# A change to a kernel

A Trainium2 kernel in raw Bass. Each change is traced through the code before it is run; then its result is given, and at the end why.

## The inputs

The reference program's inputs, by name, type and shape:

~~~text
x: float32 [50000, 128]
src: int32 [12500]
dst: int32 [12500]
edge_type_4: int32 [12500]
L0_gnn_W1_0: float32 [128, 128]
L0_gnn_W1_1: float32 [128, 128]
L0_gnn_b1: float32 [128]
L0_gnn_W2_0: float32 [128, 128]
L0_gnn_W2_1: float32 [128, 128]
L0_gnn_b2: float32 [128]
L1_gnn_W_msg: float32 [128, 128]
L1_gnn_b_msg: float32 [128]
L1_gnn_w_ih: float32 [384, 128]
L1_gnn_w_hh: float32 [384, 128]
L1_gnn_b_ih: float32 [384]
L1_gnn_b_hh: float32 [384]
L1_gnn_ln_gamma: float32 [128]
L1_gnn_ln_beta: float32 [128]
L2_gnn_W_rel: float32 [4, 128, 128]
L2_gnn_film_rel: float32 [4, 128, 256]
L2_gnn_h_bias: float32 [128]
L2_gnn_loop_w: float32 [128, 128]
L3_gnn_W_neigh: float32 [128, 128]
L3_gnn_b_neigh: float32 [128]
L3_gnn_W_self: float32 [128, 128]
L3_gnn_b_self: float32 [128]
~~~

## The kernel

This version passes the check below. Parts that the changes do not touch are left out, as marked.

~~~python
# ... lines 1 to 4 stand in the diff
F16 = mybir.dt.float16
BF16 = mybir.dt.bfloat16
I32 = mybir.dt.int32
ALU = mybir.AluOpType
ACT = mybir.ActivationFunctionType
P = 128
TPB = 4
BLK = P * TPB
LN_EPS = 1e-5
FAR = 1 << 22
NREL = 4
def cdiv(a, b):
    return -(-a // b)
def pipeline(eng, count, steps, depth):
    most = max(lag for lag, _ in steps)
    assert most <= depth
    def position(i):
        for lag, fn in steps:
            b = i - lag
            if 0 <= b < count:
                fn(b, b % depth, b // depth)
    peeled = 2 * depth
    end = (count - 1) // depth * depth
    if end <= peeled:
        for i in range(count + most):
            position(i)
        return
    for i in range(peeled):
        position(i)
    with eng.Fori(peeled // depth, end // depth) as n:
        for k in range(depth):
            for lag, fn in steps:
                fn(n * depth + (k - lag), (k - lag) % depth, n + (k - lag) // depth)
    for i in range(end, count + most):
        position(i)
def reused(b, slots):
    return not isinstance(b, int) or b >= slots
class Bench:
# ... lines 43 to 55 left out
    def sem(self, name):
        self.used.append(self.nc.alloc_semaphore(f"{self.name}_{name}"))
# ... lines 58 to 60 left out
    def settle(self, eng):
        eng.sem_inc(self.settled, 1)
# ... lines 63 to 71 left out
def block_rows(table, b, slots, tail=None):
    rows = table[bass.ds(b * BLK, BLK), :] if tail is None else table[bass.ds(b * BLK, tail * TPB), :]
    return rows.rearrange("(t p) d -> p t d", t=TPB) if slots else rows.rearrange("(p t) d -> p t d", t=TPB)
class Norm:
# ... lines 76 to 89 left out
    def statistics(self, nc, dve, x, b, u):
# ... lines 91 to 104 left out
    def inverse(self, nc, pool, minus_half, b, u):
# ... lines 106 to 109 left out
    def apply(self, nc, act, out, x, b, u, function=ACT.Relu):
        act.wait_ge(self.rstd_ready, b + 1)
        for t in range(TPB):
            last = nc.scalar.activation(out[:, t], x[:, t], function, bias=self.shift[:, u, t:t + 1],
                                        scale=self.rstd[:, u, t:t + 1])
# ... lines 115 to 137 left out
def row_stage(nc, name, c, blocks, slots, source, out, *, gather=None, mend=None, keep=None, norm=True, extra=None,
              sums=None, update=None, message=None, message_scale=None, message_bias=None, message_out=None,
              bias=None, relu=False, tail_in=None, tail_out=None, scatter=None):
    D = 6
    residual = extra is not None or (norm and not relu)
    with Bench(nc, name) as w:
# ... lines 144 to 165 left out
        hT_read = w.sem("hT_ready")
# ... lines 167 to 174 left out
        kept = w.sems("kept", D)
# ... lines 176 to 180 left out
        def input_ready(eng, u, r):
            if loads:
                eng.wait_ge(loaded[u], 16 * loads * (r + 1))
                if eng is engines.get("sync"):
                    w.settle(eng)
            if fetch is not None:
                fetch.arrived(eng, u, r)
        def slot_free(eng, b, u, r):
            if reused(b, D):
# ... lines 190 to 197 left out
                if keep is not None:
                    eng.wait_ge(kept[u], 16 * r)
        ahead = 2 if fetch is not None else 0
        @blk.sync
        def _(sp):
            engines["sync"] = sp
            def load(b, u, r):
# ... lines 205 to 207 left out
                if gather is None:
                    if tail_in is not None and isinstance(b, int) and b == blocks - 1:
                        sp.dma_start(x[0:tail_in, u], block_rows(source, b, slots, tail_in)).then_inc(loaded[u], 16)
                    else:
                        sp.dma_start(x[:, u], block_rows(source, b, slots)).then_inc(loaded[u], 16)
                if extra is not None:
                    if tail_in is not None and isinstance(b, int) and b == blocks - 1:
                        sp.dma_start(xr[0:tail_in, u], block_rows(extra, b, slots, tail_in)).then_inc(loaded[u], 16)
                    else:
                        sp.dma_start(xr[:, u], block_rows(extra, b, slots)).then_inc(loaded[u], 16)
                if sums is not None:
                    sp.dma_start(window[:, u], sums[bass.ds(b * BLK, BLK + 2 * P), :].rearrange(
                        "(t p) d -> p t d", p=P)).then_inc(loaded[u], 16)
                    sp.dma_start(same[:, u].rearrange("p t w e -> p t (w e)"),
                                 c.same_dram[bass.ds(b * BLK, BLK), :].rearrange(
                                     "(t p) d -> p t d", p=P)).then_inc(loaded[u], 16)
            def store(b, u, r):
                if update is not None and scatter is None:
                    sp.wait_ge(y_ready, b + 1)
                    w.settle(sp)
                    if tail_out is not None and isinstance(b, int) and b == blocks - 1:
                        sp.dma_start(block_rows(out, b, slots, tail_out), y[0:tail_out, u]).then_inc(y_stored[u], 16)
                    else:
                        sp.dma_start(block_rows(out, b, slots), y[:, u]).then_inc(y_stored[u], 16)
                if message is not None:
                    sp.wait_ge(msg_ready, b + 1)
                    w.settle(sp)
                    sp.dma_start(block_rows(message_out[P:, :], b, True), msg[:, u]).then_inc(msg_stored[u], 16)
                if keep is not None:
# ... lines 237 to 243 stand in the diff
                    sp.wait_ge(y_stored[u], 16 * n)
                    w.settle(sp)
                if message is not None:
                    sp.wait_ge(msg_stored[u], 16 * n)
                    w.settle(sp)
                if keep is not None:
                    sp.wait_ge(kept[u], 16 * n)
                    w.settle(sp)
        @blk.gpsimd
        def _(pool):
            if scatter is not None:
                spread = pool.value_load(c.spread[0:1, 0:1])
            def bring(b, u, r):
                if gather is not None:
                    slot_free(pool, b, u, r)
                else:
                    pool.wait_ge(loaded[u], 16 * loads * (r + 1))
                fetch.issue(nc, pool, x[:, u], b, u, r)
            def inverse(b, u, r):
                ln.inverse(nc, pool, c.minus_half, b, u)
# ... lines 264 to 270 stand in the diff
                nc.gpsimd.tensor_copy(si[:, u], scatter[:, bass.ds(b * TPB, TPB)]).then_inc(scat, 1)
                pool.wait_ge(scat, b + 1)
                w.settle(pool)
                pool.wait_ge(y_ready, b + 1)
                w.settle(pool)
                for t in range(TPB):
                    nc.gpsimd.indirect_dma_start(
# ... lines 278 to 284 stand in the diff
            if fetch is not None:
                steps.append((0, bring))
            if norm:
                steps.append((ahead, inverse))
# ... lines 289 to 296 stand in the diff
                    pool.wait_ge(y_stored[u], 64 * cdiv(blocks - u, D))
        @blk.vector
        def _(dve):
            def statistics(b, u, r):
                input_ready(dve, u, r)
                ln.statistics(nc, dve, x[:, u], b, u)
            def finish(b, u, r):
                dve.wait_ge(multiplied, b + 1)
                if update is not None:
                    if reused(b, D):
                        dve.wait_ge(y_stored[u], (64 if scatter is not None else 16) * r)
                    if early_bias:
                        dve.wait_ge(biased, b + 1)
                    elif relu:
                        nc.vector.tensor_tensor(tmp[:, u], tiles(p_y[u % 2][:, :]), over_tiles(bias), ALU.add).then_inc(linked, 1)
                    else:
                        nc.vector.tensor_tensor(tmp[:, u], tiles(p_y[u % 2][:, :]), xr[:, u], ALU.add).then_inc(linked, 1)
                    if not early_bias:
                        dve.wait_ge(linked, b + 1)
                    if early_bias:
                        op = nc.vector.tensor_tensor(y[:, u], tiles(p_y[u % 2][:, :]), tmp[:, u], ALU.add)
                    elif relu and residual:
                        op = nc.vector.scalar_tensor_tensor(flat(y[:, u]), flat(tmp[:, u]), 0.0, flat(xr[:, u]), ALU.max, ALU.add)
                    elif relu:
                        op = nc.vector.tensor_scalar(flat(y[:, u]), flat(tmp[:, u]), 0.0, None, ALU.max)
                    else:
                        op = nc.vector.tensor_tensor(y[:, u], tmp[:, u], over_tiles(bias), ALU.add)
                    op.then_inc(y_ready, 1)
                if message is not None and message_bias is not None:
                    if reused(b, D):
# ... lines 327 to 335 stand in the diff
                if norm:
# ... lines 337 to 342 stand in the diff
            def multiply(b, u, r):
                pe.wait_ge(hT_read, b + 1)
                if reused(b, 2):
                    if update is not None:
                        pe.wait_ge(y_ready, b - 1)
                    if message is not None:
                        pe.wait_ge(msg_ready, b - 1)
                if sums is not None:
                    pe.wait_ge(loaded[u], 16 * loads * (r + 1))
                for t in range(TPB):
                    left = hT[:, u, t * P:(t + 1) * P]
                    if update is not None:
                        to = p_y[u % 2][:, t * P:(t + 1) * P]
                        if sums is not None:
                            for v in range(3):
                                nc.tensor.matmul(to, same[:, u, t, v], window[:, u, t + v], start=(v == 0), stop=False)
                        last = nc.tensor.matmul(to, left, update, start=(sums is None), stop=True)
# ... lines 360 to 366 stand in the diff
                act.wait_ge(turned, b + 1)
                nc.scalar.activation(hT[:, u], p_t[u % 2][:, :], ACT.Copy).then_inc(hT_read, 1)
            def send(b, u, r):
                act.wait_ge(multiplied, b + 1)
                if reused(b, D):
                    act.wait_ge(msg_stored[u], 16 * r)
                if message_scale is not None:
                    for t in range(TPB):
                        last = nc.scalar.activation(msg[:, u, t], p_m[u % 2][:, t * P:(t + 1) * P], ACT.Copy,
                                                    scale=message_scale[:, bass.ds(b * TPB + t, 1)])
                else:
                    last = nc.scalar.activation(flat(msg[:, u]), p_m[u % 2][:, :], ACT.Copy)
                last.then_inc(msg_ready, 1)
            def apply(b, u, r):
                input_ready(act, u, r)
# ... lines 382 to 389 stand in the diff
def mean_stage(nc, name, c, blocks, slots, source, weight, total):
    D = 4
    with Bench(nc, name) as w:
        x = w.sb("x", [P, D, TPB, P])
        h = w.sb("h", [P, D, TPB, P])
        wt = w.sb("wt", [P, D, TPB])
        acc = w.ps("acc")
        ln = Norm(w, "ln", D)
        loaded = w.sems("loaded", D)
        h_ready = w.sem("h_ready")
        w_ready = w.sem("w_ready")
        multiplied = w.sem("multiplied")
        blk = w.block()
        @blk.sync
        def _(sp):
            def load(b, u, r):
                if reused(b, D):
                    sp.wait_ge(h_ready, b - D + 1)
                    w.settle(sp)
                sp.dma_start(x[:, u], block_rows(source, b, slots)).then_inc(loaded[u], 16)
            pipeline(nc.sync, blocks, [(0, load)], D)
        @blk.gpsimd
        def _(pool):
            def inverse(b, u, r):
                ln.inverse(nc, pool, c.minus_half, b, u)
            pipeline(nc.gpsimd, blocks, [(0, inverse)], D)
        @blk.vector
        def _(dve):
            def statistics(b, u, r):
                dve.wait_ge(loaded[u], 16 * (r + 1))
                ln.statistics(nc, dve, x[:, u], b, u)
            def weigh(b, u, r):
                if reused(b, D):
                    dve.wait_ge(multiplied, b - D + 1)
                nc.vector.tensor_scalar(wt[:, u], weight[:, bass.ds(b * TPB, TPB)], 1.0, None, ALU.mult).then_inc(w_ready, 1)
            pipeline(nc.vector, blocks, [(0, statistics), (0, weigh)], D)
        @blk.scalar
        def _(act):
            def rectify(b, u, r):
                if reused(b, D):
                    act.wait_ge(multiplied, b - D + 1)
                ln.apply(nc, act, h[:, u], x[:, u], b, u).then_inc(h_ready, 1)
            pipeline(nc.scalar, blocks, [(1, rectify)], D)
            act.wait_ge(multiplied, blocks)
            nc.scalar.activation(total, acc[:, 0:1], ACT.Copy)
        @blk.tensor
        def _(pe):
            def add(b, u, r):
                pe.wait_ge(h_ready, b + 1)
                pe.wait_ge(w_ready, b + 1)
                for t in range(TPB):
                    first = isinstance(b, int) and b == 0 and t == 0
                    end = isinstance(b, int) and b == blocks - 1 and t == TPB - 1
                    last = nc.tensor.matmul(acc[:, 0:1], h[:, u, t], wt[:, u, t:t + 1], start=first, stop=end)
# ... lines 444 to 450 stand in the diff
        hn = w.sb("hn", [P, H, TPB, P])
        hT = w.sb("hT", [P, H, BLK])
        rT = w.sb("rT", [P, 2, BLK])
        zT = w.sb("zT", [P, 2, BLK])
        uT = w.sb("uT", [P, 2, BLK])
        nT = w.sb("nT", [P, 2, BLK])
        dT = w.sb("dT", [P, 2, BLK])
        eT = w.sb("eT", [P, 2, BLK])
        sT = w.sb("sT", [P, 2, BLK])
        yn = w.sb("yn", [P, 2, TPB, P])
        yg = w.sb("yg", [P, 2, TPB, P])
        y = w.sb("y", [P, 2, TPB, P])
        if message is not None:
            msg = w.sb("msg", [P, H, TPB, P])
            p_m = w.ps("p_m")
        if sums is not None:
            window = w.sb("window", [P, H, TPB + 2, P])
            same = w.sb("same", [P, H, TPB, 3, P])
            tT = w.sb("tT", [P, 2, BLK])
            tR = w.sb("tR", [P, D, BLK])
            vT = w.sb("vT", [P, 2, BLK])
            yt = w.sb("yt", [P, 2, TPB, P])
# ... lines 473 to 482 left out
        loaded_sums = w.sems("loaded_sums", H)
        names = ("norm_ready", "turned", "hT_ready", "gates", "sig", "u_ready", "n_ready", "d_ready", "e_ready", "s_ready",
                 "back", "yn_ready", "yg_ready", "y_ready", "xb_ready", "summed", "tT_ready", "tR_ready",
# ... lines 486 to 488 left out
        msg_stored = w.sems("msg_stored", H)
        blk = w.block()
        ahead = 1 if fetch is not None else 0
        pool_helps = fetch is None
        def input_ready(eng, u, r):
            eng.wait_ge(loaded[u], 16 * (r + 1))
            if fetch is not None:
                fetch.arrived(eng, u, r)
# ... lines 497 to 499 left out
        def _(sp):
            def load(b, u, r):
                if reused(b, D):
                    sp.wait_ge(s["xb_ready"], b - D + 1)
                    w.settle(sp)
                    sp.wait_ge(s["norm_ready"], b - D + 1)
                    w.settle(sp)
                sp.dma_start(x[:, u], block_rows(source, b, slots)).then_inc(loaded[u], 16)
            def load_sums(b, u, r):
                if reused(b, H):
                    sp.wait_ge(s["summed"], b - H + 1)
                    w.settle(sp)
                sp.dma_start(window[:, u % H], sums[bass.ds(b * BLK, BLK + 2 * P), :].rearrange(
                    "(t p) d -> p t d", p=P)).then_inc(loaded_sums[u % H], 16)
                sp.dma_start(same[:, u % H].rearrange("p t w e -> p t (w e)"),
                             c.same_dram[bass.ds(b * BLK, BLK), :].rearrange(
                                 "(t p) d -> p t d", p=P)).then_inc(loaded_sums[u % H], 16)
            def store(b, u, r):
                sp.wait_ge(s["y_ready"], b + 1)
                w.settle(sp)
                sp.dma_start(block_rows(out, b, slots), y[:, u % 2]).then_inc(stored[u % 2], 16)
            def store_msg(b, u, r):
                sp.wait_ge(s["msg_ready"], b + 1)
                w.settle(sp)
                sp.dma_start(block_rows(message_out[P:, :], b, True), msg[:, u % H]).then_inc(msg_stored[u % H], 16)
            steps = [(0, load)]
# ... lines 526 to 533 stand in the diff
                w.settle(sp)
            if message is not None:
                for u in range(H):
                    sp.wait_ge(msg_stored[u], 16 * cdiv(blocks - u, H))
                    w.settle(sp)
        @blk.gpsimd
        def _(pool):
            def bring(b, u, r):
                pool.wait_ge(loaded[u], 16 * (r + 1))
                fetch.issue(nc, pool, x[:, u], b, u, r)
            def inverse(b, u, r):
                ln.inverse(nc, pool, c.minus_half, b, u)
            def with_beta(b, u, r):
                if reused(b, D):
                    pool.wait_ge(s["y_ready"], b - D + 1)
                input_ready(pool, u, r)
                nc.gpsimd.tensor_tensor(xb[:, u], x[:, u], over_tiles(c.beta), ALU.add).then_inc(s["xb_ready"], 1)
            def inverse2(b, u, r):
                ln2.inverse(nc, pool, c.minus_half, b, u)
            def difference(b, u, r):
# ... lines 554 to 562 stand in the diff
            def statistics(b, u, r):
                input_ready(dve, u, r)
                ln.statistics(nc, dve, x[:, u], b, u)
            def step(b, u, r):
                v, k = u % 2, u % H
                dve.wait_ge(s["sig"], b + 1)
                if reused(b, 2):
                    dve.wait_ge(s["n_ready"], b - 1)
                nc.vector.scalar_tensor_tensor(uT[:, v], p_n[:, :], c.b_hn, rT[:, v], ALU.add, ALU.mult).then_inc(s["u_ready"], 1)
                if sums is not None:
                    dve.wait_ge(s["u_ready"], b + 1)
                    nc.vector.tensor_tensor(vT[:, v], p_i[:, :], uT[:, v], ALU.add).then_inc(s["v_ready"], 1)
            def blend(b, u, r):
                v, k = u % 2, u % H
                dve.wait_ge(s["n_ready"], b + 1)
                if not pool_helps:
                    nc.vector.tensor_tensor(dT[:, v], hT[:, k], nT[:, v], ALU.subtract).then_inc(s["d_ready"], 1)
                dve.wait_ge(s["d_ready"], b + 1)
                nc.vector.tensor_tensor(eT[:, v], dT[:, v], zT[:, v], ALU.mult).then_inc(s["e_ready"], 1)
                dve.wait_ge(s["e_ready"], b + 1)
                if reused(b, 2):
                    dve.wait_ge(s["back"], b - 1)
                nc.vector.tensor_tensor(sT[:, v], eT[:, v], nT[:, v], ALU.add).then_inc(s["s_ready"], 1)
            def send(b, u, r):
                dve.wait_ge(s["msg_mult"], b + 1)
                if reused(b, H):
                    if isinstance(b, int):
                        dve.wait_ge(msg_stored[u % H], 16 * (b // H))
                    else:
                        dve.wait_ge(msg_stored[u % H], r * (16 * (D // H)) + 16 * (u // H))
                nc.vector.tensor_tensor(msg[:, u % H], tiles(p_m[:, :]), over_tiles(c.b_msg), ALU.add).then_inc(s["msg_ready"], 1)
            def statistics2(b, u, r):
                dve.wait_ge(s["back"], b + 1)
                ln2.statistics(nc, dve, tiles(p_y[u % G][:, :]), b, u)
            def finish(b, u, r):
                v = u % 2
                dve.wait_ge(s["yn_ready"], b + 1)
                nc.vector.tensor_tensor(yg[:, v], yn[:, v], over_tiles(c.gamma), ALU.mult).then_inc(s["yg_ready"], 1)
                dve.wait_ge(s["yg_ready"], b + 1)
                left = yg
                if sums is not None:
                    dve.wait_ge(s["tR_ready"], b + 1)
                    nc.vector.tensor_tensor(yt[:, v], yg[:, v], tiles(tR[:, u]), ALU.add).then_inc(s["yt_ready"], 1)
                    dve.wait_ge(s["yt_ready"], b + 1)
                    left = yt
                dve.wait_ge(s["xb_ready"], b + 1)
                if reused(b, 2):
                    if isinstance(b, int):
                        dve.wait_ge(stored[v], 16 * (b // 2))
# ... lines 612 to 621 stand in the diff
            def turn(b, u, r):
                pe.wait_ge(s["norm_ready"], b + 1)
                if reused(b, 1):
                    pe.wait_ge(s["hT_ready"], b)
                for t in range(TPB):
                    last = nc.tensor.transpose(p_t[:, t * P:(t + 1) * P], hn[:, u % H, t], c.ident[:, :])
                last.then_inc(s["turned"], 1)
            def sum_up(b, u, r):
                k = u % H
                if isinstance(b, int):
                    pe.wait_ge(loaded_sums[k], 32 * (b // H + 1))
                else:
                    pe.wait_ge(loaded_sums[k], r * (32 * (D // H)) + 32 * (u // H + 1))
                if reused(b, 1):
                    pe.wait_ge(s["tR_ready"], b)
                for t in range(TPB):
                    for v in range(3):
                        nc.tensor.matmul(p_s[:, t * P:(t + 1) * P], window[:, k, t + v], same[:, k, t, v],
                                         start=(v == 0), stop=(v == 2))
                for t in range(TPB):
                    for v in range(3):
                        last = nc.tensor.matmul(p_q[:, t * P:(t + 1) * P], same[:, k, t, v], window[:, k, t + v],
                                                start=(v == 0), stop=(v == 2))
                last.then_inc(s["summed"], 1)
            def gates(b, u, r):
                k, v = u % H, u % 2
# ... lines 648 to 651 left out
                    pe.wait_ge(s["sig"], b - G + 1)
                for g, to in ((0, p_r[u % G]), (1, p_z[u % G])):
                    last = nc.tensor.matmul(to[:, :], c.w_hh[:, g * P:(g + 1) * P], hT[:, k], start=True, stop=(sums is None))
                    if sums is not None:
                        nc.tensor.matmul(to[:, :], c.w_ih[:, g * P:(g + 1) * P], tT[:, v], start=False, stop=True)
                if reused(b, 1):
                    pe.wait_ge(s["v_ready" if sums is not None else "u_ready"], b)
                last = nc.tensor.matmul(p_n[:, :], c.w_hh[:, 2 * P:3 * P], hT[:, k], start=True, stop=True)
                if sums is not None:
                    last = nc.tensor.matmul(p_i[:, :], c.w_ih[:, 2 * P:3 * P], tT[:, v], start=True, stop=True)
                last.then_inc(s["gates"], 1)
            def messages(b, u, r):
                if reused(b, 1):
                    pe.wait_ge(s["msg_ready"], b)
                for t in range(TPB):
                    last = nc.tensor.matmul(p_m[:, t * P:(t + 1) * P], hT[:, u % H, t * P:(t + 1) * P], message,
                                            start=True, stop=True)
                last.then_inc(s["msg_mult"], 1)
            def back(b, u, r):
                pe.wait_ge(s["s_ready"], b + 1)
                if reused(b, G):
                    pe.wait_ge(s["yn_ready"], b - G + 1)
# ... lines 674 to 685 stand in the diff
            def lift(b, u, r):
                act.wait_ge(s["turned"], b + 1)
                if reused(b, H):
                    act.wait_ge(s["d_ready"], b - H + 1)
                nc.scalar.activation(hT[:, u % H], p_t[:, :], ACT.Copy).then_inc(s["hT_ready"], 1)
            def lift_sums(b, u, r):
                act.wait_ge(s["summed"], b + 1)
                if reused(b, 2):
                    act.wait_ge(s["gates"], b - 1)
                nc.scalar.activation(tT[:, u % 2], p_s[:, :], ACT.Copy).then_inc(s["tT_ready"], 1)
                if reused(b, D):
                    act.wait_ge(s["yt_ready"], b - D + 1)
                nc.scalar.activation(tR[:, u], p_q[:, :], ACT.Copy).then_inc(s["tR_ready"], 1)
            def sigmoids(b, u, r):
                v = u % 2
                act.wait_ge(s["gates"], b + 1)
                if reused(b, 2):
                    act.wait_ge(s["u_ready"], b - 1)
                nc.scalar.activation(rT[:, v], p_r[u % G][:, :], ACT.Sigmoid, bias=c.b_r)
                if reused(b, 2):
                    act.wait_ge(s["e_ready"], b - 1)
                nc.scalar.activation(zT[:, v], p_z[u % G][:, :], ACT.Sigmoid, bias=c.b_z).then_inc(s["sig"], 1)
            def candidate(b, u, r):
                v = u % 2
                act.wait_ge(s["v_ready" if sums is not None else "u_ready"], b + 1)
                if reused(b, 2):
                    act.wait_ge(s["s_ready"], b - 1)
                nc.scalar.activation(nT[:, v], (vT if sums is not None else uT)[:, v], ACT.Tanh, bias=c.b_n).then_inc(s["n_ready"], 1)
            def scale(b, u, r):
                if reused(b, 2):
                    act.wait_ge(s["yg_ready"], b - 1)
                ln2.apply(nc, act, yn[:, u % 2], tiles(p_y[u % G][:, :]), b, u, ACT.Identity).then_inc(s["yn_ready"], 1)
            def apply(b, u, r):
                if reused(b, H):
# ... lines 720 to 729 stand in the diff
    with Bench(nc, name) as w:
        xs = w.sb("xs", [P, D, 2, TPB, P])
        hn = w.sb("hn", [P, 2, 2, TPB, P])
        hT = w.sb("hT", [P, 2, 2, BLK])
        rel = w.sb("rel", [P, D, BLK], I32)
        hm = w.sb("hm", [P, 2, 2, NREL, BLK])
        ms = w.sb("ms", [P, 2, TPB, P])
        gm = w.sb("gm", [P, 2, TPB, P])
        gb = w.sb("gb", [P, 2, TPB, P])
        msg = w.sb("msg", [P, D, TPB, P])
        p_t = [w.ps(f"p_t{i}") for i in range(2)]
        p_m = [w.ps(f"p_m{i}") for i in range(2)]
        p_f = [w.ps(f"p_f{i}", (P, TPB * 2 * P)) for i in range(2)]
        lns = [Norm(w, f"ln{k}", D) for k in range(2)]
        loaded = w.sems("loaded", D)
        norm_ready = w.sem("norm_ready")
        turned = w.sem("turned")
        hT_ready = w.sem("hT_ready")
        masked = w.sem("masked")
        multiplied = w.sem("multiplied")
        ms_ready = w.sem("ms_ready")
        gm_ready = w.sem("gm_ready")
# ... lines 752 to 756 left out
        def _(sp):
            def load(b, u, r):
# ... lines 759 to 761 left out
                sp.dma_start(xs[:, u, 0], block_rows(sources, b, True)).then_inc(loaded[u], 16)
                sp.dma_start(xs[:, u, 1], block_rows(dests, b, True)).then_inc(loaded[u], 16)
                sp.dma_start(rel[:, u], c.relation_row[:, bass.ds(b * BLK, BLK)].to_broadcast([P, BLK])).then_inc(loaded[u], 16)
            def store(b, u, r):
                sp.wait_ge(msg_ready, b + 1)
                w.settle(sp)
                sp.dma_start(block_rows(message_out[P:, :], b, True), msg[:, u]).then_inc(stored[u], 16)
            pipeline(nc.sync, blocks, [(0, load), (4, store)], D)
            for u in range(D):
                sp.wait_ge(stored[u], 16 * cdiv(blocks - u, D))
                w.settle(sp)
        @blk.gpsimd
        def _(pool):
            def inverse(b, u, r):
                for k in range(2):
                    lns[k].inverse(nc, pool, c.minus_half, b, u)
            pipeline(nc.gpsimd, blocks, [(0, inverse)], D)
        @blk.vector
        def _(dve):
            def statistics(b, u, r):
                dve.wait_ge(loaded[u], 48 * (r + 1))
                for k in range(2):
                    lns[k].statistics(nc, dve, xs[:, u, k], b, u)
# ... lines 785 to 793 left out
            def finish(b, u, r):
# ... lines 795 to 803 left out
            pipeline(nc.vector, blocks, [(2, mask), (4, finish), (0, statistics)], D)
        @blk.tensor
        def _(pe):
            def turn(b, u, r):
# ... lines 808 to 814 left out
            def multiply(b, u, r):
# ... lines 816 to 830 left out
            pipeline(nc.tensor, blocks, [(3, multiply), (1, turn)], D)
        @blk.scalar
        def _(act):
            def lift(b, u, r):
# ... lines 835 to 839 left out
            def apply(b, u, r):
# ... lines 841 to 843 left out
                for k in range(2):
                    lns[k].apply(nc, act, hn[:, u % 2, k], xs[:, u, k], b, u).then_inc(norm_ready, 1)
# ... lines 846 to 855 left out
            pipeline(nc.scalar, blocks, [(4, copy_m), (2, lift), (1, apply), (4, rectify)], D)
# ... lines 857 to 907 left out
def degree_phase(nc, c):
    D, T = 4, c.tiles
    with Bench(nc, "deg") as w:
# ... lines 911 to 925 left out
        def _(dve):
# ... lines 927 to 944 left out
            pipeline(nc.vector, T, [(0, one_hot)], D)
# ... lines 946 to 967 left out
        def _(pe):
# ... lines 969 to 974 left out
            pipeline(nc.tensor, T, [(0, add)], D)
# ... lines 976 to 985 left out
def same_phase(nc, c, dst_line):
    D = 4
    with Bench(nc, "same") as w:
# ... lines 989 to 992 left out
        before = w.sb("before", [P, D, TPB])
# ... lines 994 to 1002 left out
        def _(pe):
# ... lines 1004 to 1010 left out
            pipeline(nc.tensor, c.edge_blocks, [(0, count)], D)
        @blk.scalar
        def _(act):
            act.wait_ge(counted, c.edge_blocks)
            nc.scalar.activation(c.window_count[:, :], p_count[:, :], ACT.Copy)
        @blk.sync
        def _(sp):
            def load(b, u, r):
# ... lines 1019 to 1022 left out
            def store(b, u, r):
# ... lines 1024 to 1027 left out
            pipeline(nc.sync, c.edge_blocks, [(0, load), (2, store)], D)
            for u in range(D):
                sp.wait_ge(stored[u], 16 * cdiv(c.edge_blocks - u, D))
                w.settle(sp)
        @blk.vector
        def _(dve):
# ... lines 1034 to 1060 left out
            pipeline(nc.vector, c.edge_blocks, [(0, compare)], D)
def look_up_phase(nc, name, c, column, out):
    D = 4
    with Bench(nc, name) as w:
# ... lines 1065 to 1069 left out
        def _(pool):
# ... lines 1071 to 1074 left out
            pipeline(nc.gpsimd, c.edge_blocks, [(0, bring)], D)
        @blk.vector
        def _(dve):
# ... lines 1078 to 1081 left out
            pipeline(nc.vector, c.edge_blocks, [(1, take)], D)
def scatter_check_phase(nc, c):
    with Bench(nc, "check") as w:
# ... lines 1085 to 1091 left out
        def _(dve):
# ... lines 1093 to 1098 left out
            nc.vector.tensor_copy(c.spread[:, :], p_some[0:1, 0:1]).then_inc(link, 1)
# ... lines 1100 to 1104 left out
        def _(sp):
            sp.wait_ge(link, 4)
            w.settle(sp)
            spread = sp.value_load(c.spread[0:1, 0:1])
            with sp.If(spread != 0):
# ... lines 1110 to 1113 left out
def spread_sums_phase(nc, name, c):
    T = c.tiles
    with Bench(nc, name) as w:
# ... lines 1117 to 1125 left out
        def _(sp):
            spread = sp.value_load(c.spread[0:1, 0:1])
            with sp.If(spread != 0):
# ... lines 1129 to 1139 left out
        def _(dve):
            spread = dve.value_load(c.spread[0:1, 0:1])
            with dve.If(spread != 0):
# ... lines 1143 to 1151 left out
        def _(pe):
            spread = pe.value_load(c.spread[0:1, 0:1])
            with pe.If(spread != 0):
# ... lines 1155 to 1169 left out
        def _(act):
            spread = act.value_load(c.spread[0:1, 0:1])
            with act.If(spread != 0):
                act.sem_inc(lifted, 1)
                act.sem_inc(total_free, 16)
                with act.Fori(0, T) as j:
                    act.wait_ge(summed, j + 1)
                    w.settle(act)
                    act.wait_ge(total_free, j * 16 + 16)
                    w.settle(act)
                    nc.scalar.activation(total[:, :], p_total[:, :], ACT.Copy).then_inc(lifted, 1)
def name_slots_phase(nc, c):
    D = 4
    with Bench(nc, "slots") as w:
        index = w.sb("index", [P, D, TPB], I32)
        row = w.sb("row", [P, D, TPB, 4])
        copied, filled = w.sem("copied"), w.sem("filled")
        done = w.sems("done", D)
        blk = w.block()
        @blk.vector
        def _(dve):
            nc.vector.tensor_copy(c.at_dst[:, :, 2].bitcast(I32), c.slot_of[:, :]).then_inc(filled, 1)
        @blk.gpsimd
        def _(pool):
# ... lines 1194 to 1200 stand in the diff
                nc.gpsimd.tensor_copy(index[:, u], c.write_at[:, bass.ds(b * TPB, TPB)]).then_inc(copied, 1)
                nc.gpsimd.tensor_copy(row[:, u].bitcast(I32), c.at_dst[:, bass.ds(b * TPB, TPB), :].bitcast(I32)).then_inc(copied, 1)
                pool.wait_ge(copied, b * 2 + 2)
                w.settle(pool)
                for t in range(TPB):
                    nc.gpsimd.indirect_dma_start(
# ... lines 1207 to 1216 stand in the diff
    with Bench(nc, "cols") as w:
        t = w.sb("t", [P, c.tiles])
        n = w.sb("n", [P, c.tiles])
        link = w.sem("link")
        blk = w.block()
        @blk.vector
        def _(dve):
            nc.vector.tensor_tensor(t[:, :], c.at_dst[:, :, 0], c.at_src[:, :, 0], ALU.mult).then_inc(link, 1)
            nc.vector.tensor_tensor(c.slot_weight[:, :], c.at_dst[:, :, 1], c.real[:, :], ALU.mult)
            nc.vector.tensor_copy(c.mend_at[:, :], c.at_src[:, :, 2].bitcast(I32))
            nc.vector.tensor_tensor(c.b_last[:, :], c.rows["b_neigh"][:, :], c.rows["b_self"][:, :], ALU.add)
            dve.wait_ge(link, 1)
            nc.vector.tensor_tensor(n[:, :], t[:, :], c.apart[:, :], ALU.mult).then_inc(link, 1)
            dve.wait_ge(link, 2)
            nc.vector.tensor_scalar(c.minus_norm[:, :], n[:, :], -1.0, None, ALU.mult)
def gate_bias_phase(nc, c):
    with Bench(nc, "gbias") as w:
        part = w.sb("part", [P, 1])
        mean = w.sb("mean", [P, 1])
        p_g = w.ps("p_g")
        link, multiplied = w.sem("link"), w.sem("multiplied")
        blk = w.block()
# ... lines 1239 to 1253 left out
def build(nc, args, out):
# ... lines 1255 to 1258 left out
    c.edge_blocks = c.tiles // TPB
# ... lines 1260 to 1277 left out
    with ExitStack() as ctx:
# ... lines 1279 to 1293 left out
        c.ones, c.spread = sb("ones", [P, 1]), sb("spread", [1, 1], I32)
# ... lines 1295 to 1305 left out
        E, N = c.edge_blocks, c.node_blocks
# ... lines 1307 to 1314 left out
        row_stage(nc, "s0a", c, E, True, x, s_h1, gather=c.src_row, keep=s_x0, update=W["W1_0"], bias=R["b1"], relu=True,
                  message=W["W1_1"], message_scale=c.minus_norm, message_out=c.msg)
        spread_sums_phase(nc, "sum1", c)
        row_stage(nc, "d0a", c, E, True, x, d_h1, gather=c.dst_row, keep=d_x0, update=W["W1_0"], bias=R["b1"], relu=True,
# ... lines 1319 to 1334 left out
        row_stage(nc, "s2", c, E, True, s_x2, s_x3, mend=(d_x2, c.mend_at), keep=s_x2m, update=W["loop_w"], bias=R["h_bias"])
# ... lines 1336 to 1343 left out
def kernel(**inputs):
    import numpy as np
    import concourse.bacc as bacc
    from concourse import mybir as mb
    from concourse.bass_utils import run_bass_kernel_spmd
# ... lines 1349 to 1377 left out
~~~

## The check

Each version is built for the chip and then run in the instruction-level simulator with its race detector on. The run must end, and the outputs must be finite and agree with the reference within bounds. A version can fail by a data race, a semaphore race, a deadlock, NaN or inf, wrong values, a read of memory that it has not written, or a refusal by the build. The simulator fills memory that was never written with NaN and refuses most reads of bytes that still belong to an earlier tile. The race detector takes semaphore waits and drains, with what follows from them, as order. Queue order serves between TensorE's matmuls and transposes, except in the row-tile case below; on another engine it does not order a compute instruction's write after an earlier compute instruction's read, whatever the distance. It also counts as data races, when nothing orders them, two engines on one PSUM bank and 32-partition quadrant, reads included; two matmuls from different row tiles of one tiling mode into one bank and quadrant; and two Pool instructions in which different Q7 cores both read or both write the same 16 partitions, the cores being counted from each operand's start partition. A wait on an engine's compute instruction covers its earlier compute instructions. Most reads of SBUF or PSUM bytes last written under another tensor's name are refused, padding included.

## Change 1, to the kernel above

~~~diff
--- before.py
+++ after.py
@@ -1,4 +1,5 @@
 from contextlib import ExitStack
+from functools import partial
 import concourse.bass as bass
 from concourse import mybir
 F32 = mybir.dt.float32
@@ -237,7 +238,7 @@
                     input_ready(sp, u, r)
                     w.settle(sp)
                     sp.dma_start(block_rows(keep, b, True), x[:, u]).then_inc(kept[u], 16)
-            pipeline(nc.sync, blocks, [(0, load), (ahead + 3, store)], D)
+            pipeline(nc.sync, blocks, [(0, load), (ahead + 4, store)], D)
             for u in range(D):
                 n = cdiv(blocks - u, D)
                 if update is not None and scatter is None:
@@ -264,7 +265,7 @@
             def add_bias(b, u, r):
                 pool.wait_ge(loaded[u], 16 * loads * (r + 1))
                 nc.gpsimd.tensor_tensor(tmp[:, u], xr[:, u], over_tiles(bias), ALU.add).then_inc(biased, 1)
-            def spread(b, u, r):
+            def spread_out(b, u, r, in_turn):
                 if reused(b, D):
                     pool.wait_ge(y_stored[u], 64 * r)
                     w.settle(pool)
@@ -278,7 +279,7 @@
                         out=out, out_offset=bass.IndirectOffsetOnAxis(ap=si[:, u, t:t + 1], axis=0),
                         in_=y[:, u, t], in_offset=None, bounds_check=out.shape[0] - 1,
                         oob_is_err=False).then_inc(y_stored[u], 16)
-                    with pool.If(spread != 0):
+                    if in_turn:
                         pool.wait_ge(y_stored[u], 64 * r + 16 * (t + 1))
                         w.settle(pool)
             steps = []
@@ -289,8 +290,11 @@
             if early_bias:
                 steps.append((ahead + 1, add_bias))
             if scatter is not None:
-                steps.append((ahead + 3, spread))
-            if steps:
+                with pool.If(spread == 0):
+                    pipeline(nc.gpsimd, blocks, steps + [(ahead + 4, partial(spread_out, in_turn=False))], D)
+                with pool.If(spread != 0):
+                    pipeline(nc.gpsimd, blocks, steps + [(ahead + 4, partial(spread_out, in_turn=True))], D)
+            elif steps:
                 pipeline(nc.gpsimd, blocks, steps, D)
             if scatter is not None:
                 for u in range(D):
@@ -327,9 +331,9 @@
                         dve.wait_ge(msg_stored[u], 16 * r)
                     nc.vector.tensor_tensor(msg[:, u], tiles(p_m[u % 2][:, :]), over_tiles(message_bias), ALU.add).then_inc(msg_ready, 1)
             if norm:
-                pipeline(nc.vector, blocks, [(ahead + 3, finish), (ahead, statistics)], D)
+                pipeline(nc.vector, blocks, [(ahead + 4, finish), (ahead, statistics)], D)
             else:
-                pipeline(nc.vector, blocks, [(ahead + 3, finish)], D)
+                pipeline(nc.vector, blocks, [(ahead + 4, finish)], D)
         @blk.tensor
         def _(pe):
             def turn(b, u, r):
@@ -337,6 +341,8 @@
                     pe.wait_ge(norm_ready, b + 1)
                 else:
                     input_ready(pe, u, r)
+                if reused(b, 2):
+                    pe.wait_ge(hT_read, b - 1)
                 for t in range(TPB):
                     last = nc.tensor.transpose(p_t[u % 2][:, t * P:(t + 1) * P], hn[:, u, t], c.ident[:, :])
                 last.then_inc(turned, 1)
@@ -360,7 +366,7 @@
                     if message is not None:
                         last = nc.tensor.matmul(p_m[u % 2][:, t * P:(t + 1) * P], left, message, start=True, stop=True)
                 last.then_inc(multiplied, 1)
-            pipeline(nc.tensor, blocks, [(ahead + 2, multiply), (ahead + 1, turn)], D)
+            pipeline(nc.tensor, blocks, [(ahead + 2, turn), (ahead + 3, multiply)], D)
         @blk.scalar
         def _(act):
             def lift(b, u, r):
@@ -382,8 +388,8 @@
                 ln.apply(nc, act, hn[:, u], x[:, u], b, u).then_inc(norm_ready, 1)
             steps = []
             if message is not None and message_bias is None:
-                steps.append((ahead + 3, send))
-            steps.append((ahead + 2, lift))
+                steps.append((ahead + 4, send))
+            steps.append((ahead + 3, lift))
             if norm:
                 steps.append((ahead + 1, apply))
             pipeline(nc.scalar, blocks, steps, D)
@@ -444,7 +450,7 @@
                 last.then_inc(multiplied, 1)
             pipeline(nc.tensor, blocks, [(1, add)], D)
 def gru_stage(nc, name, c, blocks, slots, source, out, *, mend=None, sums=None, message=None, message_out=None):
-    D, H = 6, 3
+    D, H = 8, 4
     with Bench(nc, name) as w:
         x = w.sb("x", [P, D, TPB, P])
         xb = w.sb("xb", [P, D, TPB, P])
@@ -526,8 +532,8 @@
             if sums is not None:
                 steps.append((1, load_sums))
             if message is not None:
-                steps.append((4, store_msg))
-            steps.append((ahead + 5, store))
+                steps.append((ahead + 4, store_msg))
+            steps.append((ahead + 7, store))
             pipeline(nc.sync, blocks, steps, D)
             for u in range(2):
                 sp.wait_ge(stored[u], 16 * cdiv(blocks - u, 2))
@@ -554,9 +560,9 @@
                 pool.wait_ge(s["n_ready"], b + 1)
                 nc.gpsimd.tensor_tensor(dT[:, u % 2], hT[:, u % H], nT[:, u % 2], ALU.subtract).then_inc(s["d_ready"], 1)
             steps = [(0, bring)] if fetch is not None else []
-            steps += [(ahead + 4, inverse2), (ahead, inverse), (ahead + 1, with_beta)]
             if pool_helps:
-                steps.append((ahead + 3, difference))
+                steps.append((ahead + 5, difference))
+            steps += [(ahead + 6, inverse2), (ahead, inverse), (ahead + 1, with_beta)]
             pipeline(nc.gpsimd, blocks, steps, D)
         @blk.vector
         def _(dve):
@@ -612,10 +618,10 @@
                     else:
                         dve.wait_ge(stored[v], r * (16 * (D // 2)) + 16 * (u // 2))
                 nc.vector.tensor_tensor(y[:, v], left[:, v], xb[:, u], ALU.add).then_inc(s["y_ready"], 1)
-            steps = [(ahead + 3, step), (ahead + 4, statistics2), (ahead, statistics)]
+            steps = [(ahead + 6, statistics2), (ahead + 5, blend), (ahead + 4, step), (ahead, statistics)]
             if message is not None:
-                steps.append((ahead + 3, send))
-            steps += [(ahead + 5, finish), (ahead + 3, blend)]
+                steps.append((ahead + 4, send))
+            steps.append((ahead + 7, finish))
             pipeline(nc.vector, blocks, steps, D)
         @blk.tensor
         def _(pe):
@@ -674,12 +680,12 @@
                 for t in range(TPB):
                     last = nc.tensor.transpose(p_y[u % G][:, t * P:(t + 1) * P], sT[:, u % 2, t * P:(t + 1) * P], c.ident[:, :])
                 last.then_inc(s["back"], 1)
-            steps = [(ahead + 4, back)]
+            steps = [(ahead + 6, back), (ahead + 2, turn)]
             if sums is not None:
-                steps.append((ahead + 1, sum_up))
-            steps += [(ahead + 2, gates), (ahead + 1, turn)]
+                steps.append((ahead + 2, sum_up))
+            steps.append((ahead + 3, gates))
             if message is not None:
-                steps.append((ahead + 2, messages))
+                steps.append((ahead + 3, messages))
             pipeline(nc.tensor, blocks, steps, D)
         @blk.scalar
         def _(act):
@@ -720,10 +726,10 @@
                     act.wait_ge(s["turned"], b - H + 1)
                 input_ready(act, u, r)
                 ln.apply(nc, act, hn[:, u % H], x[:, u], b, u).then_inc(s["norm_ready"], 1)
-            steps = [(ahead + 2, lift), (ahead + 3, sigmoids)]
+            steps = [(ahead + 3, lift)]
             if sums is not None:
-                steps.append((ahead + 2, lift_sums))
-            steps += [(ahead + 1, apply), (ahead + 3, candidate), (ahead + 4, scale)]
+                steps.append((ahead + 3, lift_sums))
+            steps += [(ahead + 5, candidate), (ahead + 4, sigmoids), (ahead + 1, apply), (ahead + 6, scale)]
             pipeline(nc.scalar, blocks, steps, D)
 def film_stage(nc, name, c, blocks, sources, dests, message_out):
     D = 4
@@ -1194,7 +1200,7 @@
             pool.wait_ge(filled, 1)
             w.settle(pool)
             spread = pool.value_load(c.spread[0:1, 0:1])
-            def send(b, u, r):
+            def send(b, u, r, in_turn):
                 if reused(b, D):
                     pool.wait_ge(done[u], 64 * r)
                     w.settle(pool)
@@ -1207,10 +1213,13 @@
                         out=c.table, out_offset=bass.IndirectOffsetOnAxis(ap=index[:, u, t:t + 1], axis=0),
                         in_=row[:, u, t], in_offset=None, bounds_check=c.table.shape[0] - 1,
                         oob_is_err=False).then_inc(done[u], 16)
-                    with pool.If(spread != 0):
+                    if in_turn:
                         pool.wait_ge(done[u], 64 * r + 16 * (t + 1))
                         w.settle(pool)
-            pipeline(nc.gpsimd, c.edge_blocks, [(0, send)], D)
+            with pool.If(spread == 0):
+                pipeline(nc.gpsimd, c.edge_blocks, [(0, partial(send, in_turn=False))], D)
+            with pool.If(spread != 0):
+                pipeline(nc.gpsimd, c.edge_blocks, [(0, partial(send, in_turn=True))], D)
             for u in range(D):
                 pool.wait_ge(done[u], 64 * cdiv(c.edge_blocks - u, D))
 def columns_phase(nc, c):
~~~

### Trace

1. The diff, hunk by hunk:
 - import of `partial`.
 - `row_stage` SP: store lag `ahead + 3` to `ahead + 4` (x, y, msg, `kept`, `y_stored`).
 - `row_stage` Pool: `spread` becomes `spread_out`, with `in_turn` chosen at build time under two `pool.If` copies of the pipeline; the name no longer shadows the loaded value.
 - `row_stage` DVE: finish at `ahead + 4`.
 - PE `turn`: new wait on `hT_read`; order becomes turn at `ahead + 2`, multiply at `ahead + 3` (p_t, p_y, p_m).
 - ACT: send `ahead + 4`, lift `ahead + 3`.
 - `gru_stage`: D, H from 6, 3 to 8, 4; new lags on all five engines, and new orders on all but SP.
 - `name_slots_phase`: `send` split in the same way.

2. Pipeline bound. `assert most <= depth`: `row_stage` has D=6 and `ahead = 2 if fetch is not None else 0`, so the largest lag is 6, allowed. `gru_stage` has ahead at most 1, so 1+7=8 with D=8, allowed. For depth 6 the loop starts at position 12, so a lag of 6 gives b=6 with `n + (k - 6) // 6 = n - 1`, the right round. In the gru, position 16 with lag 8 gives b=8, also right. A lag equal to the depth means block b's late step stands in the same position as the early step of block b+D. Order within a position therefore matters.

3. `row_stage` PE and ACT. At position i (ahead 0), PE does turn(i-2), multiply(i-3); ACT does send(i-4), lift(i-3), apply(i-1). turn(b) waits `hT_read >= b-1`, which is lift(b-2), at ACT position b+1. multiply(i-3) waits `hT_read >= i-2`, lift(i-3), at ACT position i, whose input turn(i-3) is at PE position i-1. No cycle there. Is p_t[u%2] protected when turn runs first? The new wait closes it: lift(b-2) has read the bank. For hT[:, u], lift(b) waits `turned >= b+1`, and turn(b) follows multiply(b-6) on PE; the wait covers the earlier instruction.

4. p_y and p_m. multiply(b) waits `y_ready >= b-1` and `msg_ready >= b-1`, i.e. finish(b-2) and send(b-2). Those run one position earlier than multiply(b), so they never wait on it. The bank is free of readers when PE writes, which the Trainium skill's bank rule requires.

5. SP in `row_stage` where ahead is 2. The step list is `[(0, load), (ahead + 4, store)]`, so lags are 0 and 6 with D=6. Position 6 runs `load(6)` and then `store(0)`. Does load(6) need anything that store(0) issues? `slot_free` has `if reused(b, D):` and under it `if keep is not None: eng.wait_ge(kept[u], 16 * r)`. For b=6, u=0, r=1 this is `kept[0] >= 16`. The only printed increment is `sp.dma_start(block_rows(keep, b, True), x[:, u]).then_inc(kept[u], 16)` inside `store`; for u=0 the first one is store(0).

6. Who runs `slot_free`? In `bring`: `if gather is not None: slot_free(pool, b, u, r)`, otherwise Pool waits on `loaded[u]`. So for a gather the waiting engine is Pool. There, bring(6) waits on `kept[0]`, SP's position 6 has a load with no x transfer, and store(0) can go on once finish(0) is done; finish(0) needs multiply(0), at PE position 5. The printed chain does not need bring(6). The gather calls `s0a` and `d0a` show no cycle from this.

7. Without a gather, x is written by SP: `sp.dma_start(x[:, u], block_rows(source, b, slots))`. The call `row_stage(nc, "s2", c, E, True, s_x2, s_x3, mend=(d_x2, c.mend_at), keep=s_x2m, ...)` has no gather, has a mend and has keep. Lines 205 to 207, at the top of `load`, are left out. The printed split in `bring` leaves the slot wait to the loader when there is no gather, and `slot_free` takes `eng`; without a wait there x[:, 0] could be overwritten while still being read. So load(6) on SP carries `kept[0] >= 16`. That `mend` makes `fetch` is also in left-out lines; `fetch.issue` after `loaded` in the non-gather arm of `bring` is written for that case. Hence ahead=2.

8. Trace of `s2`. SP positions 0 to 5 issue load(0) to load(5); store(b) needs `0 <= i - 6`, so none runs. Position 6 reaches load(6) first and stops at `kept[0] >= 16`. kept[0] is 0, since store(0) stands after load(6) on the same in-order queue. Nothing else increments `kept`. SP waits for ever. Before the change the lag was 5: store(0) ran in position 5, ahead of load(6), and the same wait closed. The fault needs at least 7 edge blocks (blocks > 6). `E` is `c.tiles // TPB`, and `c.tiles` is set in left-out lines, but D=6 slots and peeled loops of 12 positions point to more.

9. Do the other waits for slot reuse hold at lag 6? For xr, load(6) waiting on finish(0) would meet DVE position 6, where finish(0) precedes statistics(4); multiply(0) is at PE position 5. That closes. Stages without fetch have store at lag 4, so store(0) precedes load(6) by two positions. Only keep with mend forms the cycle.

10. `gru_stage`, position i, ahead 0. PE: back(i-6), turn(i-2), sum_up(i-2), gates(i-3), messages(i-3). back waits blend(i-6), at DVE position i-1, and scale(i-7) when G is 1, at ACT position i-1. gates(i-3) waits step(i-4) at DVE position i, which follows statistics2(i-6), fed by back(i-6) already issued, and blend(i-5), fed by candidate(i-5), which precedes sigmoids on ACT. No cycle. G stands in left-out lines.

11. Its buffers: candidate(b) waits `s_ready >= b-1`, freeing nT and, through the chain, dT and eT. yg(b) against the earlier read by y(b-2): finish(b-1) waits on its own `yg_ready`, which covers y(b-2). `stored[v]` uses `r * (16 * (D // 2)) + 16 * (u // 2)`; with D=8, b//2 = 4r + u//2, right. H=4 divides 8, so the `msg_stored` and `loaded_sums` formulas hold. Its store at lag 8 with ahead 1 comes after load in a position, but load waits on `xb_ready` and `norm_ready` only, not on a store.

12. The Pool splits: `spread` is tested against 0 both ways, so just one arm runs; the increments are 64 per block in either, and the closing waits on `y_stored` and `done` agree. `in_turn` only adds waits. No loss of order seen.

13. Forecast. The fault met first is in `s2`: SP waits in load(6) for `kept[0]`, raised only by store(0) further along its own queue. It holds on every schedule. What remains uncertain is the left-out head of `load` and the block count. A hang is expected.

Verdict before the run: it deadlocks (chance of passing: 10 in 100).

### Result

The version deadlocked.

~~~text
DeadlockException: Deadlock detected!
simulate(): machine quiescent with 10 timeline(s) still parked — deadlock:
  Core 0: SP waits for an instruction of its own.
  The program has branches, so an instruction said to be still to come may never run.
  Core 0: SP is stuck at I-5367 (EventSemaphore, just before kernel.py:220): d0a_kept0 (Sem137) is 0 and must be >= 16. SP I-5377 (DMACopy, kernel.py:240) would add 16, but comes 7 instructions after this wait, on the same engine; 3 more instructions would add to it.
  Core 0: ACT is stuck at I-7243 (Activation, kernel.py:114): d0a_ln_rstd_ready (Sem103) is 4 and must be >= 5. PL I-5881 (TensorTensor, kernel.py:110) would add 1, but comes 12 instructions after I-5862, where PL is stuck; 14 more instructions would add to it.
  Core 0: PL is stuck at I-5862 (EventSemaphore, just before kernel.py:129): d0a_kept0 (Sem137) is 0 and must be >= 16. SP I-5377 (DMACopy, kernel.py:240) would add 16, but comes 7 instructions after I-5367, where SP is stuck; 3 more instructions would add to it.
  Core 0: DVE is stuck at I-6342 (EventSemaphore, just before kernel.py:93): d0a_loaded0 (Sem111) is 32 and must
~~~

## Trying a fix

Step 5 found it, though in d0a, which step 6 cleared: SP at I-5367 stands before line 220, the `window` load, wanting `d0a_kept0` at 16, while I-5377 follows on SP. DVE's line is cut. The repair must put store(b) ahead of load(b + 6); swapping the steps keeps lag `ahead + 4`.

~~~diff
--- before.py
+++ after.py
@@ -239,5 +239,5 @@
                     w.settle(sp)
                     sp.dma_start(block_rows(keep, b, True), x[:, u]).then_inc(kept[u], 16)
-            pipeline(nc.sync, blocks, [(0, load), (ahead + 4, store)], D)
+            pipeline(nc.sync, blocks, [(ahead + 4, store), (0, load)], D)
             for u in range(D):
                 n = cdiv(blocks - u, D)
~~~

At lag 6, store(0) now precedes load(6), so `kept[0]` can reach 16. Its needs, finish(0) and multiply(0), rest on loads 0 to 5. At lag 4, store(0) precedes load(4); finish(0) stands before statistics(4) on DVE, so that closes too. No buffer or count changes. The printed gru waits show no such cycle, but stages after d0a have not run, and a hidden fault there is the main risk. Chance of passing: 82 in 100.

The patched version passed the check.

The pass confirms that the swap cures the deadlock; it was not run on a chip. "must put store(b) ahead of load(b + 6)" is too strong: only the `keep` copy has to come ahead. The lag stays `ahead + 4`, but SP issues loads and stores in the order that `ahead + 3` gave with `load` first, so `load(b + ahead + 4)` again stands behind the store waits of block b. That part of the change is given up.

## Why change 1 failed

A queue that runs in order cannot pass a wait whose increment stands behind it on the same queue. This comes from the code and the message; SP's wait on `kept0` stands at the left-out head of `load`, so that it is there in `d0a` rests on the message. Lag 5 protected these lines, one position short of D. The Trainium skill's debugging page lists unsatisfiable semaphore waits as a cause of hangs, so a chip would hang too; not run.

The trace in hindsight. The forecast of a hang was right. Step 5 decided it: `load(6)` precedes `store(0)` at lag 6.

Step 6 is right that SP's load has no x transfer in a gather stage, but "So for a gather the waiting engine is Pool" and "store(0) can go on" are false for `d0a`: SP itself stops at `kept0` as well. "show no cycle from this" is false for `d0a`; the message as shown names no fault in `s0a`, which is built earlier. Step 9's "Only keep with mend forms the cycle" fails for the same reason, and step 13's "The fault met first is in `s2`" too: `d0a` is built earlier.

Step 7 inferred the SP wait and `ahead` for `mend` from left-out lines. The result confirms such a wait for `d0a`; the failing run stopped before it could show one in `s2`, and the pass of the patched version does not show one either. The block-count doubt is settled for `d0a`: slot 0 was reused.

To carry over. When a store's lag in a software pipeline is raised to the depth, check on that engine's queue whether the slot-reuse wait of block b + D now stands ahead of the store of block b that satisfies it, in every stage whose `ahead` gives that lag, gather stages included.
